# First full version of the fused gate scaling plus tanh recurrence kernel, written in raw Bass with hand-placed semaphores on all five engines

A Trainium2 kernel in raw Bass, reviewed for correctness before it was run.

## The reference

~~~python
import numpy as np
import jax
import jax.numpy as jnp
def _softmax(x, axis=-1):
    return jax.nn.softmax(x, axis=axis)
def _gelu(x):
    return jax.nn.gelu(x, approximate=True)
def _silu(x):
    return jax.nn.silu(x)
def _sigmoid(x):
    return jax.nn.sigmoid(x)
def _layernorm(x, axis=-1, eps=1e-05):
    m = jnp.mean(x, axis=axis, keepdims=True)
    v = jnp.var(x, axis=axis, keepdims=True)
    return (x - m) / jnp.sqrt(v + eps)
def _scatter_add(tgt, idx, src, axis=0):
    return tgt.at[idx].add(src)
def _segment_sum(src, seg, n):
    return jax.ops.segment_sum(src, seg, n)
kernel_name = 'mk_cond_resid_d2_seqx_r4_b7c9f4'
def setup_inputs(seed: int=0):
    np.random.seed(seed)
    _w = jnp.asarray
    def _rec_inputs():
        import jax
        import jax.numpy as jnp
        _rk = jax.random.key(seed)
        x = -0.000125 + 0.9999 * jax.random.normal(jax.random.fold_in(_rk, 1), (32, 256, 256), jnp.float32)
        _lenS = 256 - jax.random.randint(jax.random.fold_in(_rk, 7), (32,), 0, max(1, 256 // 4) + 1, jnp.int32)
        _lenS2 = 256 - jax.random.randint(jax.random.fold_in(_rk, 8), (32,), 0, max(1, 256 // 4) + 1, jnp.int32)
        cond_1024 = 0.00782532 + 1.00527 * jax.random.normal(jax.random.fold_in(_rk, 11), (32, 256), jnp.float32)
        return (x, cond_1024)
    x, cond_1024 = _rec_inputs()
    def _L0_cond_setup():
        import jax, jax.numpy as jnp
        import numpy as np
        INV_SQRT2 = 0.7071067811865476
        key = jax.random.key(seed)
        k1, k2, k3, k4 = jax.random.split(key, 4)
        B, N, d = (8, 1024, 256)
        scale = 1.0 / np.sqrt(d)
        return {'v': jax.random.normal(k1, (B, N, d), dtype=jnp.float32), 'q_pool': jax.random.normal(k2, (B, d), dtype=jnp.float32), 'W1': jax.random.normal(k3, (d, d), dtype=jnp.float32) * scale, 'b1': jnp.zeros((d,), dtype=jnp.float32), 'W2': jax.random.normal(k4, (d, d), dtype=jnp.float32) * scale, 'b2': jnp.zeros((d,), dtype=jnp.float32)}
    _L0_cond_all = _L0_cond_setup()
    _L0_cond_in = {k: v for k, v in _L0_cond_all.items() if k in ('W1', 'b1', 'W2', 'b2')}
    del _L0_cond_all
    def _L1_cond_setup():
        import jax, jax.numpy as jnp
        import numpy as np
        N, T, D, H = (64, 128, 256, 256)
        key = jax.random.key(seed)
        k1, k2, k3, k4 = jax.random.split(key, 4)
        x = jax.random.normal(k1, (N, T, D), dtype=jnp.float32)
        h0 = jax.random.normal(k2, (N, H), dtype=jnp.float32)
        Wx = jax.random.normal(k3, (D, H), dtype=jnp.float32) / np.sqrt(D)
        Wh = jax.random.normal(k4, (H, H), dtype=jnp.float32) / np.sqrt(H)
        b = jnp.zeros((H,), dtype=jnp.float32)
        return {'x': x, 'h0': h0, 'Wx': Wx, 'Wh': Wh, 'b': b}
    _L1_cond_all = _L1_cond_setup()
    _L1_cond_in = {k: v for k, v in _L1_cond_all.items() if k in ('Wx', 'Wh', 'b')}
    del _L1_cond_all
    return {'x': x, 'cond_1024': cond_1024, 'L0_cond_W1': _L0_cond_in['W1'], 'L0_cond_b1': _L0_cond_in['b1'], 'L0_cond_W2': _L0_cond_in['W2'], 'L0_cond_b2': _L0_cond_in['b2'], 'L1_cond_Wx': _L1_cond_in['Wx'], 'L1_cond_Wh': _L1_cond_in['Wh'], 'L1_cond_b': _L1_cond_in['b']}
def reference(x, cond_1024, L0_cond_W1, L0_cond_b1, L0_cond_W2, L0_cond_b2, L1_cond_Wx, L1_cond_Wh, L1_cond_b):
    import jax
    import jax.numpy as jnp
    def _L0_cond_ref(v, q_pool, W1, b1, W2, b2):
        import jax, jax.numpy as jnp
        import numpy as np
        INV_SQRT2 = 0.7071067811865476
        B, N, d = v.shape
        h = jax.nn.silu(q_pool @ W1.T + b1)
        gate = jax.nn.sigmoid(h @ W2.T + b2)[:, None, :]
        levels = int(np.log2(N))
        a = v
        details = []
        for _ in range(levels):
            e, o = (a[:, 0::2], a[:, 1::2])
            details.append((e - o) * INV_SQRT2)
            a = (e + o) * INV_SQRT2
        a = a * gate
        for dc in reversed(details):
            dc = dc * gate
            e = (a + dc) * INV_SQRT2
            o = (a - dc) * INV_SQRT2
            n = e.shape[1]
            a = jnp.stack([e, o], axis=2).reshape(B, 2 * n, d)
        return v + a
    def _L1_cond_ref(x, h0, Wx, Wh, b):
        import jax, jax.numpy as jnp
        import numpy as np
        N, T, D, H = (64, 128, 256, 256)
        xW = jnp.einsum('ntd,dh->nth', x, Wx) + b
        xW_t = jnp.swapaxes(xW, 0, 1)
        def step(prev_h, xw):
            next_h = jnp.tanh(prev_h @ Wh + xw)
            return (next_h, next_h)
        _, h_t = jax.lax.scan(step, h0, xW_t)
        return jnp.swapaxes(h_t, 0, 1)
    x = x + _L0_cond_ref(x, cond_1024, L0_cond_W1, L0_cond_b1, L0_cond_W2, L0_cond_b2)
    x = x + _L1_cond_ref(x, cond_1024, L1_cond_Wx, L1_cond_Wh, L1_cond_b)
    return x
_drawn_inputs = setup_inputs
def setup_inputs(seed=0):
    import zlib
    import numpy as np
    out = dict(_drawn_inputs(seed))
    spreads = {'L0_cond_b1': (0.0, 0.8), 'L0_cond_b2': (0.0, 0.8), 'L1_cond_b': (0.0, 0.475)}
    factors = {}
    for name, (base, spread) in spreads.items():
        noise = np.random.default_rng([zlib.crc32(name.encode()), seed]).standard_normal(out[name].shape)
        drawn = base * np.exp(spread * noise) if base else spread * noise
        out[name] = jnp.asarray(drawn.astype(out[name].dtype))
    for name, factor in factors.items():
        out[name] = (out[name] * factor).astype(out[name].dtype)
    return out
~~~

## The kernel

A first version; none has passed the check yet.

The Haar analysis and synthesis cancel because every coefficient is scaled by the same gate, so the first layer becomes `x * (2 + sigmoid(.))`, written as `0.5 * tanh + 2.5`. The recurrence keeps the state transposed. The bias, `x1 @ Wx` and `h @ Wh` are accumulated in the same PSUM columns, so a single Tanh per half produces the next state. Sixteen-step chunks alternate between two sets of banks. The projections, the x and h transposes, the residual add and the DMAs are slotted between recurrence steps.

~~~python
from contextlib import ExitStack
import concourse.bass as bass
from concourse import mybir
F32 = mybir.dt.float32
BF16 = mybir.dt.bfloat16
ALU = mybir.AluOpType
ACT = mybir.ActivationFunctionType
P = 128
DMA = 16
def build(nc, x, cond, w1, b1, w2, b2, wx, wh, b, out):
    B, T, D = x.shape
    HALVES = D // P
    TS = P // B
    CT = 512 // P
    CS = CT * TS
    PS = 2 * CS
    PT = 2 * CT
    PAIRS = T // PS
    CHUNKS = T // CS
    LOAD = DMA * TS
    assert (B, D, HALVES) == (32, 256, 2) and T % PS == 0 and PAIRS >= 3
    x_view = x.rearrange("b (c t q) d -> c q b t d", t=CT, q=TS)
    out_view = out.rearrange("b (c t q) d -> c q b t d", t=CT, q=TS)
    with ExitStack() as ctx:
        def sb(name, shape, dt=F32):
            return ctx.enter_context(nc.sbuf_tensor(name, shape, dt))
        def sem(name):
            return ctx.enter_context(nc.semaphore(name))
        w1_sb = sb("w1_sb", [P, HALVES, D])
        w2_sb = sb("w2_sb", [P, HALVES, D])
        wx_sb = sb("wx_sb", [P, HALVES, D])
        wh_sb = sb("wh_sb", [P, HALVES, D])
        cond_sb = sb("cond_sb", [B, D])
        gate_bias_rows = sb("gate_bias_rows", [B, P])
        b_rows = sb("b_rows", [P, D])
        identity = sb("identity", [P, P])
        ones = sb("ones", [P, 512], BF16)
        w1_t = sb("w1_t", [P, HALVES, D])
        w2_t = sb("w2_t", [P, HALVES, D])
        q_t = sb("q_t", [P, HALVES, B])
        gate_bias = sb("gate_bias", [P, 2 * HALVES])
        z = sb("z", [P, HALVES, B])
        tanh_z = sb("tanh_z", [P, HALVES, B])
        silu2 = sb("silu2", [P, HALVES, B])
        g_t = sb("g_t", [P, HALVES, B])
        g_t_tile = sb("g_t_tile", [P, HALVES, TS, B])
        g_rows = sb("g_rows", [P, D])
        b_hi = sb("b_hi", [P, D], BF16)
        b_rest = sb("b_rest", [P, D])
        b_mid = sb("b_mid", [P, D], BF16)
        b_last = sb("b_last", [P, D])
        b_split = sb("b_split", [P, D], BF16)
        x_raw = sb("x_raw", [P, 2, CT, D])
        x1_rows = sb("x1_rows", [P, T // TS, D])
        x1_t = sb("x1_t", [P, HALVES, 2, CS * B])
        h_t = sb("h_t", [P, HALVES, PS, B])
        out_rows = sb("out_rows", [P, 2, CT, D])
        pre = [[ctx.enter_context(nc.psum_tensor(f"pre_{m}{s}", [P, CS * B], F32)) for s in range(2)]
               for m in range(HALVES)]
        x_t_ps = [ctx.enter_context(nc.psum_tensor(f"x_t_ps_{k}", [P, CT * P], F32)) for k in range(HALVES)]
        h_rows_ps = [ctx.enter_context(nc.psum_tensor(f"h_rows_ps_{s}", [P, 512], F32)) for s in range(2)]
        w1_t_ps, w2_t_ps = pre[0][1], pre[1][1]
        z1_ps = h_rows_ps[0][:, 0:HALVES * B]
        z2_ps = h_rows_ps[0][:, HALVES * B:2 * HALVES * B]
        q_t_ps = h_rows_ps[1][:, 0:HALVES * B]
        gate_bias_ps = h_rows_ps[1][:, HALVES * B:HALVES * B + B]
        g_rows_ps = h_rows_ps[1][:, 0:D]
        cond_loaded = sem("cond_loaded")
        gate_bias_zeroed = sem("gate_bias_zeroed")
        w1_loaded = sem("w1_loaded")
        w2_loaded = sem("w2_loaded")
        wx_loaded = sem("wx_loaded")
        wh_loaded = sem("wh_loaded")
        b_zeroed = sem("b_zeroed")
        b_loaded = sem("b_loaded")
        identity_zeroed = sem("identity_zeroed")
        identity_ready = sem("identity_ready")
        ones_ready = sem("ones_ready")
        q_transposed = sem("q_transposed")
        q_ready = sem("q_ready")
        w1_transposed = sem("w1_transposed")
        w1_t_ready = sem("w1_t_ready")
        w2_transposed = sem("w2_transposed")
        w2_t_ready = sem("w2_t_ready")
        z1_product = sem("z1_product")
        z2_product = sem("z2_product")
        z_ready = sem("z_ready")
        tanh_z_ready = sem("tanh_z_ready")
        silu_ready = sem("silu_ready")
        g_t_ready = sem("g_t_ready")
        g_tile_ready = sem("g_tile_ready")
        g_transposed = sem("g_transposed")
        g_rows_ready = sem("g_rows_ready")
        b_step = sem("b_step")
        b_split_ready = sem("b_split_ready")
        x_loaded = [sem(f"x_loaded_{s}") for s in range(2)]
        x_transposed = sem("x_transposed")
        x1_t_ready = sem("x1_t_ready")
        x1_rows_ready = sem("x1_rows_ready")
        inputs_laid = sem("inputs_laid")
        pre_ready = [sem(f"pre_ready_{m}") for m in range(HALVES)]
        h_ready = [sem(f"h_ready_{m}") for m in range(HALVES)]
        h_rows_ready = sem("h_rows_ready")
        out_ready = sem("out_ready")
        out_stored = [sem(f"out_stored_{s}") for s in range(2)]
        block = ctx.enter_context(nc.Block())
        @block.sync
        def _(sp):
            def load(c, slot):
                for q in range(TS):
                    sp.dma_start(x_raw[q * B:(q + 1) * B, slot, :, :], x_view[c, q]).then_inc(x_loaded[slot], DMA)
            def store(c, slot):
                for q in range(TS):
                    sp.dma_start(out_view[c, q], out_rows[q * B:(q + 1) * B, slot, :, :])\
                        .then_inc(out_stored[slot], DMA)
            def turn(i, first=False, before_last=False, last=False):
                for s in range(2):
                    c = 2 * i + s
                    if not last and not (s == 1 and before_last):
                        sp.wait_ge(x_transposed, HALVES * (c + 2))
                        sp.wait_ge(x1_rows_ready, c + 2)
                        load(c + 3, 1 - s)
                    if not (first and s == 0):
                        sp.wait_ge(out_ready, CT * c)
                        store(c - 1, 1 - s)
            load(0, 0)
            load(1, 1)
            sp.wait_ge(x_transposed, HALVES)
            sp.wait_ge(x1_rows_ready, 1)
            load(2, 0)
            turn(0, first=True)
            with sp.Fori(1, PAIRS - 2) as i:
                turn(i)
            turn(PAIRS - 2, before_last=True)
            turn(PAIRS - 1, last=True)
            sp.wait_ge(out_ready, CT * CHUNKS)
            store(CHUNKS - 1, 1)
            for s in range(2):
                sp.wait_ge(out_stored[s], LOAD * (CHUNKS // 2))
        @block.gpsimd
        def _(pool):
            nc.gpsimd.memset(identity[:], 0.0).then_inc(identity_zeroed, 1)
            nc.gpsimd.memset(gate_bias_rows[:], 0.0).then_inc(gate_bias_zeroed, 1)
            nc.gpsimd.memset(b_rows[:], 0.0).then_inc(b_zeroed, 1)
            pool.wait_ge(identity_zeroed, 1)
            nc.gpsimd.affine_select(out=identity[:], in_=identity[:], compare_op=ALU.not_equal, fill=1.0, base=0,
                                    pattern=[[-1, P]], channel_multiplier=1).then_inc(identity_ready, 1)
            nc.gpsimd.memset(ones[:], 1.0).then_inc(ones_ready, 1)
        @block.scalar
        def _(act):
            act.dma_start(cond_sb[:], cond).then_inc(cond_loaded, DMA)
            act.dma_start(w1_sb[:], w1.rearrange("(k p) n -> p k n", p=P)).then_inc(w1_loaded, DMA)
            act.wait_ge(gate_bias_zeroed, 1)
            act.dma_start(gate_bias_rows[0:HALVES, :], b1.rearrange("(k p) -> k p", p=P)).then_inc(cond_loaded, DMA)
            act.dma_start(gate_bias_rows[HALVES:2 * HALVES, :], b2.rearrange("(k p) -> k p", p=P))\
               .then_inc(cond_loaded, DMA)
            act.dma_start(w2_sb[:], w2.rearrange("(k p) n -> p k n", p=P)).then_inc(w2_loaded, DMA)
            act.dma_start(wx_sb[:], wx.rearrange("(k p) n -> p k n", p=P)).then_inc(wx_loaded, DMA)
            act.wait_ge(b_zeroed, 1)
            for r in range(3):
                act.dma_start(b_rows[32 * r:32 * r + 1, :], b.rearrange("(a n) -> a n", a=1)).then_inc(b_loaded, DMA)
            act.dma_start(wh_sb[:], wh.rearrange("(k p) n -> p k n", p=P)).then_inc(wh_loaded, DMA)
            for layer in range(2):
                act.wait_ge(z_ready, layer + 1)
                nc.scalar.activation(tanh_z[:], z[:], ACT.Tanh, scale=0.5).then_inc(tanh_z_ready, 1)
            def step(t, s):
                slot, r = s // CS, s % CS
                for m in range(HALVES):
                    act.wait_ge(pre_ready[m], t + 1)
                    nc.scalar.activation(h_t[:, m, s, :], pre[m][slot][:, r * B:(r + 1) * B], ACT.Tanh)\
                        .then_inc(h_ready[m], 1)
            with act.Fori(0, PAIRS) as i:
                for s in range(PS):
                    step(PS * i + s, s)
        @block.tensor
        def _(pe):
            def transpose_x(slot, n):
                k, tile = n // CT, n % CT
                done = nc.tensor.transpose(x_t_ps[k][:, tile * P:(tile + 1) * P],
                                           x_raw[:, slot, tile, k * P:(k + 1) * P], identity[:])
                if tile == CT - 1:
                    done.then_inc(x_transposed, 1)
            def lay_bias(slot, m):
                nc.tensor.matmul(pre[m][slot][:], b_split[:, m * P:(m + 1) * P], ones[:],
                                 start=True, stop=False, skip_group_check=True)
            def lay_input(slot, n):
                k, m, tile = n // (2 * CT), n // CT % 2, n % CT
                cols = slice(tile * P, (tile + 1) * P)
                done = nc.tensor.matmul(pre[m][slot][:, cols], wx_sb[:, k, m * P:(m + 1) * P], x1_t[:, k, slot, cols],
                                        start=False, stop=False, skip_group_check=True)
                if n == 4 * CT - 1:
                    done.then_inc(inputs_laid, 1)
            def recur(s, k, m):
                slot, r = s // CS, s % CS
                return nc.tensor.matmul(pre[m][slot][:, r * B:(r + 1) * B], wh_sb[:, k, m * P:(m + 1) * P],
                                        h_t[:, k, (s - 1) % PS, :], start=False, stop=(k == 1), skip_group_check=True)
            def transpose_h(tile, half):
                done = nc.tensor.transpose(h_rows_ps[tile % 2][:, half * P:(half + 1) * P],
                                           h_t[:, half, tile * TS:(tile + 1) * TS, :].rearrange("p s b -> p (s b)"),
                                           identity[:])
                if half == HALVES - 1:
                    done.then_inc(h_rows_ready, 1)
            pe.wait_ge(identity_ready, 1)
            pe.wait_ge(cond_loaded, 3 * DMA)
            for k in range(HALVES):
                nc.tensor.transpose(q_t_ps[:, k * B:(k + 1) * B], cond_sb[:, k * P:(k + 1) * P], identity[0:B, 0:B])
            nc.tensor.transpose(gate_bias_ps, gate_bias_rows[:], identity[0:B, 0:B]).then_inc(q_transposed, 1)
            pe.wait_ge(w1_loaded, DMA)
            for k in range(HALVES):
                for m in range(HALVES):
                    done = nc.tensor.transpose(w1_t_ps[:, k * D + m * P:k * D + (m + 1) * P],
                                               w1_sb[:, m, k * P:(k + 1) * P], identity[:])
            done.then_inc(w1_transposed, 1)
            pe.wait_ge(w2_loaded, DMA)
            for k in range(HALVES):
                for m in range(HALVES):
                    done = nc.tensor.transpose(w2_t_ps[:, k * D + m * P:k * D + (m + 1) * P],
                                               w2_sb[:, m, k * P:(k + 1) * P], identity[:])
            done.then_inc(w2_transposed, 1)
            pe.wait_ge(x_loaded[0], LOAD)
            for n in range(HALVES * CT):
                transpose_x(0, n)
            pe.wait_ge(q_ready, 1)
            pe.wait_ge(w1_t_ready, 1)
            for m in range(HALVES):
                for k in range(HALVES):
                    done = nc.tensor.matmul(z1_ps[:, m * B:(m + 1) * B], w1_t[:, k, m * P:(m + 1) * P], q_t[:, k, :],
                                            start=(k == 0), stop=(k == HALVES - 1))
            done.then_inc(z1_product, 1)
            pe.wait_ge(silu_ready, 1)
            pe.wait_ge(w2_t_ready, 1)
            for m in range(HALVES):
                for k in range(HALVES):
                    done = nc.tensor.matmul(z2_ps[:, m * B:(m + 1) * B], w2_t[:, k, m * P:(m + 1) * P], silu2[:, k, :],
                                            start=(k == 0), stop=(k == HALVES - 1))
            done.then_inc(z2_product, 1)
            pe.wait_ge(g_tile_ready, 1)
            for k in range(HALVES):
                done = nc.tensor.transpose(g_rows_ps[:, k * P:(k + 1) * P],
                                           g_t_tile[:, k, :, :].rearrange("p s b -> p (s b)"), identity[:])
            done.then_inc(g_transposed, 1)
            pe.wait_ge(ones_ready, 1)
            pe.wait_ge(b_split_ready, 3)
            pe.wait_ge(wx_loaded, DMA)
            for m in range(HALVES):
                lay_bias(0, m)
            for k in range(HALVES):
                pe.wait_ge(x1_t_ready, k + 1)
                for n in range(2 * CT):
                    lay_input(0, k * 2 * CT + n)
            pe.wait_ge(x_loaded[1], LOAD)
            for n in range(HALVES * CT):
                transpose_x(1, n)
            pe.wait_ge(wh_loaded, DMA)
            pe.wait_ge(q_ready, 3)
            def fill(i, s, first, last):
                c, slot, r = 2 * i + s // CS, s // CS, s % CS
                group, phase = r // TS, r % TS
                if not (last and slot == 1):
                    if r == 0:
                        pe.wait_ge(x1_t_ready, HALVES * (c + 1) + 1)
                        lay_bias(1 - slot, 0)
                        lay_bias(1 - slot, 1)
                    if r == 2 * CT:
                        pe.wait_ge(x1_t_ready, HALVES * (c + 1) + 2)
                    lay_input(1 - slot, r)
                if phase in (0, TS - 1) and not last:
                    if r == 0:
                        pe.wait_ge(x_loaded[slot], LOAD * (i + 2))
                    transpose_x(slot, 2 * group + phase // (TS - 1))
                if phase in (1, 2) and not (first and slot == 0 and group == 0):
                    tile = (CT * slot + group - 1) % PT
                    if phase == 1 and not (first and CT * slot + group - 1 < 2):
                        pe.wait_ge(out_ready, CT * c + group - 2)
                    transpose_h(tile, phase - 1)
            def turn(i, first=False, last=False):
                for s in range(PS):
                    t = PS * i + s
                    if not (first and s == 0):
                        pe.wait_ge(h_ready[0], t)
                    recur(s, 0, 0)
                    if not (first and s == 0):
                        pe.wait_ge(h_ready[1], t)
                    recur(s, 1, 0).then_inc(pre_ready[0], 1)
                    recur(s, 0, 1)
                    recur(s, 1, 1).then_inc(pre_ready[1], 1)
                    fill(i, s, first, last)
            turn(0, first=True)
            with pe.Fori(1, PAIRS - 1) as i:
                turn(i)
            turn(PAIRS - 1, last=True)
            for m in range(HALVES):
                pe.wait_ge(h_ready[m], T)
            pe.wait_ge(out_ready, T // TS - 2)
            for m in range(HALVES):
                transpose_h(PT - 1, m)
        @block.vector
        def _(dve):
            def scale_rows(c, slot, load_count):
                dve.wait_ge(x_loaded[slot], load_count)
                nc.vector.tensor_tensor(x1_rows[:, bass.ds(CT * c, CT), :], x_raw[:, slot, :, :],
                                        g_rows[:].unsqueeze(1).to_broadcast([P, CT, D]), ALU.mult)\
                    .then_inc(x1_rows_ready, 1)
            def scale_transposed(c, slot, k):
                dve.wait_ge(x_transposed, HALVES * c + k + 1)
                nc.vector.tensor_tensor(x1_t[:, k, slot, :].rearrange("p (s b) -> p s b", b=B),
                                        x_t_ps[k][:].rearrange("p (s b) -> p s b", b=B),
                                        g_t[:, k, :].unsqueeze(1).to_broadcast([P, CS, B]), ALU.mult)\
                    .then_inc(x1_t_ready, 1)
            def add_rows(j, slot, tile):
                dve.wait_ge(h_rows_ready, j + 1)
                nc.vector.tensor_tensor(out_rows[:, slot, tile, :], h_rows_ps[tile % 2][:, 0:D],
                                        x1_rows[:, bass.ds(j, 1), :].rearrange("p a d -> p (a d)"), ALU.add)\
                    .then_inc(out_ready, 1)
            dve.wait_ge(q_transposed, 1)
            nc.vector.tensor_copy(q_t[:].rearrange("p k b -> p (k b)"), q_t_ps).then_inc(q_ready, 1)
            nc.vector.tensor_copy(gate_bias[:], gate_bias_ps[:, 0:2 * HALVES]).then_inc(q_ready, 1)
            dve.wait_ge(w1_transposed, 1)
            nc.vector.tensor_copy(w1_t[:].rearrange("p k n -> p (k n)"), w1_t_ps[:]).then_inc(w1_t_ready, 1)
            dve.wait_ge(w2_transposed, 1)
            nc.vector.tensor_copy(w2_t[:].rearrange("p k n -> p (k n)"), w2_t_ps[:]).then_inc(w2_t_ready, 1)
            dve.wait_ge(q_ready, 2)
            nc.vector.tensor_copy(h_t[:, :, PS - 1, :], q_t[:]).then_inc(q_ready, 1)
            dve.wait_ge(b_loaded, 3 * DMA)
            nc.vector.tensor_copy(b_hi[:], b_rows[:]).then_inc(b_step, 1)
            nc.vector.memset(b_split[:], 0.0).then_inc(b_step, 1)
            dve.wait_ge(b_step, 2)
            nc.vector.tensor_tensor(b_rest[:], b_rows[:], b_hi[:], ALU.subtract).then_inc(b_step, 1)
            dve.wait_ge(b_step, 3)
            nc.vector.tensor_copy(b_mid[:], b_rest[:]).then_inc(b_step, 1)
            dve.wait_ge(b_step, 4)
            nc.vector.tensor_tensor(b_last[:], b_rest[:], b_mid[:], ALU.subtract).then_inc(b_step, 1)
            dve.wait_ge(b_step, 5)
            nc.vector.tensor_copy(b_split[0:32, :], b_hi[0:32, :]).then_inc(b_split_ready, 1)
            nc.vector.tensor_copy(b_split[32:64, :], b_mid[32:64, :]).then_inc(b_split_ready, 1)
            nc.vector.tensor_copy(b_split[64:96, :], b_last[64:96, :]).then_inc(b_split_ready, 1)
            for layer, (z_product, z_ps, half) in enumerate(((z1_product, z1_ps, 1.0), (z2_product, z2_ps, 0.5))):
                dve.wait_ge(z_product, 1)
                for m in range(HALVES):
                    done = nc.vector.tensor_scalar(z[:, m, :], z_ps[:, m * B:(m + 1) * B], half,
                                                   gate_bias[:, layer * HALVES + m:layer * HALVES + m + 1],
                                                   ALU.mult, ALU.add)
                done.then_inc(z_ready, 1)
                dve.wait_ge(tanh_z_ready, layer + 1)
                if layer == 0:
                    nc.vector.scalar_tensor_tensor(out=silu2[:], in0=tanh_z[:], scalar=1.0, in1=z[:],
                                                   op0=ALU.add, op1=ALU.mult).then_inc(silu_ready, 1)
            nc.vector.tensor_scalar(g_t[:], tanh_z[:], 0.5, 2.5, ALU.mult, ALU.add).then_inc(g_t_ready, 1)
            dve.wait_ge(g_t_ready, 1)
            for k in range(HALVES):
                done = nc.vector.tensor_copy(g_t_tile[:, k, :, :], g_t[:, k, :].unsqueeze(1).to_broadcast([P, TS, B]))
            done.then_inc(g_tile_ready, 1)
            for k in range(HALVES):
                scale_transposed(0, 0, k)
            dve.wait_ge(g_transposed, 1)
            nc.vector.tensor_copy(g_rows[:], g_rows_ps).then_inc(g_rows_ready, 1)
            for k in range(HALVES):
                scale_transposed(1, 1, k)
            dve.wait_ge(g_rows_ready, 1)
            scale_rows(0, 0, LOAD)
            scale_rows(1, 1, LOAD)
            def turn(i, first=False, last=False):
                for s in range(2):
                    c = 2 * i + s
                    for group in range(CT):
                        j = CT * c + group - 1
                        tile, slot = (group - 1) % CT, s if group else 1 - s
                        if not (first and s == 0 and group == 0):
                            if tile == 0 and not first:
                                dve.wait_ge(out_stored[slot], LOAD * i)
                            add_rows(j, slot, tile)
                        if not last and group == 0:
                            scale_rows(c + 2, s, LOAD * (i + 2))
                        if not last and group == 2:
                            dve.wait_ge(inputs_laid, c + 1)
                            scale_transposed(c + 2, s, 0)
                    if not last:
                        scale_transposed(c + 2, s, 1)
            turn(0, first=True)
            with dve.Fori(1, PAIRS - 1) as i:
                turn(i)
            turn(PAIRS - 1, last=True)
            add_rows(T // TS - 1, 1, CT - 1)
_INS = ["x", "cond_1024", "L0_cond_W1", "L0_cond_b1", "L0_cond_W2", "L0_cond_b2", "L1_cond_Wx", "L1_cond_Wh",
        "L1_cond_b"]
def kernel(**inputs):
    import numpy as np
    import concourse.bacc as bacc
    from concourse.bass_utils import run_bass_kernel_spmd
    nc = bacc.Bacc("TRN2", target_bir_lowering=False, num_devices=1)
    arrays, args = {}, []
    for name in _INS:
        a = np.ascontiguousarray(inputs[name])
        arrays[f"in_{name}"] = a
        args.append(nc.dram_tensor(f"in_{name}", a.shape, mybir.dt.from_np(a.dtype), kind="ExternalInput").ap())
    args.append(nc.dram_tensor("out_dram", inputs["x"].shape, F32, kind="ExternalOutput").ap())
    build(nc, *args)
    r = run_bass_kernel_spmd(nc, [arrays], core_ids=[0])
    return r.results[0]["out_dram"]
~~~

## The check

The check is the build for the chip, then a run in the instruction-level simulator with its race detector on. The run must end, and the outputs must be finite and agree with the reference within bounds. The ways it can end:

A. it passes
B. a data race: two accesses to the same memory (SBUF, PSUM or DRAM) that nothing orders, a PSUM bank conflict among them
C. a semaphore race: a wait that different increments can meet, or an increment or clear that is not ordered with a wait and can change what the wait sees
D. deadlock or hang: instructions wait on each other for ever, whether the build finds the cycle, the simulator stops, or the run times out
E. NaN or inf turns up in an output or on the way
F. wrong values: finite, but they differ from the reference by more than the check allows
G. a read of memory that was never written or still holds another tile's data, or an access out of bounds
H. the build refuses the kernel: no space, an operand or instruction that the hardware rules do not allow, or a check of the builder such as low-precision accumulation
I. the chip stops the program with an error

## The review, before the run

Constants: TS=4, CT=4, CS=16, PS=32, PAIRS=8, CHUNKS=16, LOAD=64. SBUF use is about 122 KB per partition. PSUM uses exactly eight banks: four `pre`, two `x_t_ps`, two `h_rows_ps`.

**`pre` banks (PE writes, ACT reads).** Before `recur(s, 0, 0)` PE waits `h_ready[0] >= t`, so ACT has finished the previous read of `pre[0]`. `pre[1]` is written only after `h_ready[1] >= t`. `fill` writes only the other slot's banks. Its first `lay_bias(1 - slot, ...)`, at r=0, follows both waits, so ACT's step-15 or step-31 read is over. `lay_bias` has `start=True` over all 512 columns, and every later matmul there accumulates.

**Prologue aliases.** `w1_t_ps` and `w2_t_ps` are released by `w1_t_ready` and `w2_t_ready`. `z2` overwrites the `z1` bank after `silu_ready`. The m=1 `start` clears written-bits only after the m=0 group has closed. `g_rows_ps` is read before `x1_t_ready` reaches 3, and PE waits for 3 before any `transpose_h`.

**`x_t_ps`.** Chunk c+2 is transposed during chunk c. k=0 starts after `x1_t_ready >= 2(c+1)+1`, and k=1 starts at r=8 after `2(c+1)+2`. Each wait proves that DVE has read that bank.

**`x1_t`.** DVE overwrites chunk c's slot after `inputs_laid >= c+1`. That count is 1 after the prologue and c+2 after chunk c, so it is exact.

**`h_rows_ps`.** Tile j waits `out_ready >= j-1`, so tile j-2 has left the bank. Tiles 0 and 1 skip the wait safely. `h_rows_ready` reaches 63 in the loop and 64 in the tail, matching `add_rows(63)`.

**`h_t`.** ACT rewrites a slot only after `pre_ready >= t+1`, and PE issues that recurrence after transposing the slot's old tile. Slot 31 is seeded from `q_t` under `q_ready >= 3`.

**`x_raw`.** `load(c + 3, 1 - s)` waits `x_transposed >= 2(c+2)` and `x1_rows_ready >= c+2`, both readers of chunk c+1. Loads cover 0–2 (prologue), 3–4, 5–14 and 15. Readers wait `LOAD * (i + 2)`, the full count, with only one load in flight per slot.

**`out_rows`.** Tile 0 waits `out_stored[slot] >= LOAD * i`, exactly i earlier stores. Stores run from 0 to 15, and the final waits are 512 each.

**Deadlock.** `load(c+2)` needs PE through chunk c-2 and is wanted at chunk c. `store(c-2)` needs `out_ready >= 4(c-1)`, met at DVE chunk c-1 group 0 and wanted at chunk c group 1. PE's wait at group 3 needs `add_rows(4c)`, fed by PE group 1. The last pair asks for `x1_t_ready` 31 and 32, and 32 increments exist. No cycle was found.

**Same-engine DVE reads.** The bias split steps wait on `b_step` 2 to 5. `gate_bias` and `q_t` are covered by `q_ready >= 2`, and `g_t` and `g_rows` have their own waits. `x1_rows` has no direct wait. The chain through `x1_rows_ready`, the load and `x_loaded` covers chunks up to 13. For chunks 14 and 15 the order comes from a later `scale_transposed` increment, through PE and back via `h_rows_ready`.

**Uninitialised data.** `b_rows` and `gate_bias_rows` are zeroed before their partial DMAs, and `b_split` before its three quadrant copies. Rows 0, 32 and 64 hold the three bf16 parts of the bias.

**Layout and numerics.** Row `q*32+b` and column `r*B+b` agree through load, transpose, gate tile and store. W1 and W2 are transposed, Wx and Wh are not, as the reference needs. `silu2` is twice silu, undone by `half=0.5`. Data matmuls are fp32, and the three-part bias keeps nearly fp32 accuracy. No VectorE instruction takes two PSUM inputs.

**Least trust.** The register-valued waits and dynamic slices inside the `Fori` loops, such as `bass.ds(j, 1)` with its rearrange and `x_view[c, q]`, depend on the builder accepting them. Next is the `x1_rows` ordering, which relies on DVE completing in order.

A 0.78, B 0.06, C 0.03, D 0.03, E 0.01, F 0.03, G 0.01, H 0.04, I 0.01

Forecast: A

## The result

The version passed the check.

## Why

The check passed. No earlier try and no run with a part left out is shown, so what follows is read from the code, and every slip named below is not run.

**`pre` banks.** After step 0, PE passes `pe.wait_ge(h_ready[0], t)` and `pe.wait_ge(h_ready[1], t)` before `fill`. At r = 0, `lay_bias(1 - slot, ...)` therefore finds ACT finished with step t-1, the last read of those banks. While ACT reads one slot's banks, `fill` writes the other slot's. Moving `lay_bias` ahead of the two waits would have left a PE write and an ACT read of one bank unordered.

**Accumulation.** Among the recurrence's matmuls into `pre`, only `lay_bias` has `start=True`, and it writes all 512 columns. `lay_input` and `recur` then add to them. With `start=True` on `lay_input`, each 128-column piece would clear the written-bits of the whole bank. Later matmuls without it would overwrite bias or input terms in the other columns, giving finite wrong values.

**`x_t_ps`.** Chunk c+2 goes into half 0 from r = 0 and half 1 from r = 8. The waits `HALVES * (c + 1) + 1` and `+ 2` on `x1_t_ready` show that DVE has read chunk c+1 out of that half. Without the second wait, PE could read an unfinished k = 1 part of `x1_t` and write the bank DVE was reading.

**`x_raw`.** The clearest case is in the prologue. PE transposes chunk 0 early, but `scale_rows(0, 0, LOAD)` comes only after the gate chain. `x_transposed` alone would let `load(2, 0)` overwrite rows still to be scaled; `sp.wait_ge(x1_rows_ready, 1)` prevents that. `load(3)` is protected the same way by count 2.

**`h_rows_ps`.** Tile j = 4c + group - 1 waits for `out_ready` at 4c + group - 2, which is j - 1. Tile j - 2, the last user of that bank, has been added. One count less would allow a transpose over a bank under read. The tail waits for 62 before tile 63.

**`out_rows`.** Chunk 2i + s has i earlier stores in its slot, each worth 64, and DVE waits for `LOAD * i`. A lower count would let DVE write under a store in flight.

**`x1_t`.** `inputs_laid >= c + 1` is exact but not the only protection. Chunk c is laid before PE finishes transposing half 0 of chunk c+2, and DVE also waits for that transpose. With PE completing in order, that second wait already implies the first.

**`x1_rows`.** No DVE wait names `x1_rows_ready`. For chunks up to 13 it travels through SP: chunk c+2 is loaded only after chunk c is scaled, and `scale_rows(c + 2, ...)` waits for that load before `add_rows` reads chunk c. For chunks 14 and 15 the order rests on later `scale_transposed` increments, returned through PE and `h_rows_ready`.

**Numbers.** The gate scales every Haar coefficient alike, so the first layer is x * (2 + gate), which `0.5, 2.5` computes from the tanh. Rows 1 to 31, 33 to 63 and 65 to 95 of `b_split` come from `b_rows` and are multiplied by `ones`. The `b_rows` memset is what makes them zero.

One pass does not settle which waits are strictly needed, how large the error margin is, or how fast the kernel runs.

## On a chip

The simulator pass does not settle on silicon the `x1_rows` reads of chunks 14 and 15, whose order rests on a later VectorE instruction's increment. The Trainium skill, "VectorE: DVE Perf Modes", reports that a VectorE read directly after a VectorE write can be stale without a semaphore; here, by the code, other VectorE instructions and a trip through PE lie between. No chip run is shown.

## The review in hindsight

The forecast was right. What decided it was counting each reuse against its release: `x1_t_ready` for the two `x_t_ps` halves, `out_ready >= j-1` for `h_rows_ps`, `LOAD * i` for `out_rows`, and the load and store ranges around the peeled trips.

The treatment of `x1_rows` was the most useful step. It noticed that DVE has no direct wait, found the route through the loads up to chunk 13, and separated the last two chunks, where that route ends.

The least trust went to builder acceptance of register-valued waits and dynamic slices. The pass closes that for this build. The review called the `inputs_laid` count exact, which is correct, but did not say that the `x_transposed` wait already implies it. That is an omission, not an error.

## What to carry to other kernels

In a hand-synchronised pipeline, write down for every reused buffer the last reader of the old contents and the exact count that proves it finished, then check that count in the prologue, the steady trips and the peeled last trips. Where a same-engine dependency has no direct wait, follow it through the other engines and find the trip at which that route stops. In PSUM accumulation on trn2, the Trainium skill, "PSUM — Partial Sum Buffer", says that a matmul flagged as the first of its group clears the written-bits of the whole bank in the quadrants it writes, so check that none is issued there while another group in that bank is still accumulating.
